# A change to a kernel

A Trainium2 kernel in raw Bass. Each change is traced through the code before it is run; then its result is given, and at the end why.

## The inputs

From the reference program:

~~~python
kernel_name = 'mk_cond_seq_d4_seqx_r8_f69d2c'
~~~

The reference program's inputs, by name, type and shape:

~~~text
x: float32 [64, 32, 128]
condB_safetyscore: float32 [64]
itok_B_6_14: int32 [64]
itok_B_0_7: int32 [64]
condB_theta: float32 [64]
condB_phi: float32 [64]
L0_cond_U: float32 [128, 32]
L0_cond_V: float32 [128, 32]
L0_cond_safety_bias: float32 [128]
L0_cond_gate_w1: float32 [32, 128]
L0_cond_gate_b1: float32 [32]
L0_cond_gate_w2: float32 [1, 32]
L0_cond_gate_b2: float32 [1]
L0_cond_resp_w: float32 [128, 32]
L0_cond_resp_b: float32 [128]
L1_cond_ln_g: float32 [128]
L1_cond_ln_b: float32 [128]
L1_cond_subj_emb: float32 [32, 64]
L1_cond_hyp_w1: float32 [64, 128]
L1_cond_hyp_b1: float32 [128]
L1_cond_hyp_w2: float32 [128, 128]
L1_cond_hyp_b2: float32 [128]
L1_cond_sty_w1: float32 [128, 64]
L1_cond_sty_b1: float32 [64]
L1_cond_sty_w2: float32 [64, 256]
L1_cond_sty_b2: float32 [256]
L1_cond_router_w: float32 [128, 8]
L1_cond_exp_w1: float32 [8, 128, 512]
L1_cond_exp_b1: float32 [8, 512]
L1_cond_exp_w2: float32 [8, 512, 128]
L1_cond_exp_b2: float32 [8, 128]
L2_cond_Wi: float32 [8, 128, 512]
L2_cond_bi: float32 [8, 512]
L2_cond_Wo: float32 [8, 512, 128]
L2_cond_bo: float32 [8, 128]
L2_cond_gamma: float32 [8, 128]
L2_cond_beta: float32 [8, 128]
~~~

## The kernel

This version passes the check below. Parts that the changes do not touch are left out, as marked.

~~~python
import concourse.bass as bass
from concourse import mybir
from contextlib import ExitStack
F32, BF16, I32 = mybir.dt.float32, mybir.dt.bfloat16, mybir.dt.int32
ALU, ACT, AX = mybir.AluOpType, mybir.ActivationFunctionType, mybir.AxisListType
P = 128
D = 128
NS, T = 64, 32
NT = NS * T
TILES = NT // P
SPT = P // T
GT = 4
GROUPS = TILES // GT
# ... lines 14 to 19 stand in the diff
SUBJ, SE, SH = 32, 64, 128
NB1 = 2 * TILES + E - 1
NB2 = (NS + E * (SPT - 1)) // SPT
NLAG = 4
LAG = 3
RING = 4
XW = D + 12
C_SLOT, C_GATE, C_COS, C_SIN = D, D + 2, D + 4, D + 8
EPS_GS, EPS_LN, EPS_T, EPS_SP, EPS_L2 = 1e-8, 1e-5, 1e-8, 1e-8, 1e-12
PI = 3.141592653589793
PI2_HI, PI2_LO = 6.28125, 2 * PI - 6.28125
ROUND = 12582912.0
def cond_seq_kernel(nc, x, score, ids1, ids2, theta, phi, U, V, safety_bias, gate_w1, gate_b1, gate_w2,
# ... lines 33 to 36 left out
    with ctx:
        def sb(name, shape, dt=F32):
            return ctx.enter_context(nc.sbuf_tensor(name, shape, dt))
        def sem(name):
            return ctx.enter_context(nc.semaphore(name))
        w2 = sb("w2", [P, E, FC, D])
        wo = sb("wo", [P, E, FC, D])
        brow = sb("brow", [E, 2, FF])
        bexp1 = sb("bexp1", [E, NB1])
        bexp2 = sb("bexp2", [E, NB2])
        bh1 = sb("bh1", [P, FC, NB1])
        bh2 = sb("bh2", [P, FC, NB2])
        b2blk = sb("b2blk", [P, RING, D])
# ... lines 50 to 56 stand in the diff
        c_gb1, c_gw2, c_lng, c_lnb, c_hb1, c_hb2, c_sb1, c_sg, c_sbt = range(9)
        biasrow = sb("biasrow", [1, 2, D])
        gb2 = sb("gb2", [NS, 1])
        emb = sb("emb", [SUBJ, SE])
        hw1 = sb("hw1", [SE, SH])
        hw2 = sb("hw2", [SH, SH])
# ... lines 63 to 65 left out
        smp = sb("smp", [NS, 3])
        id1 = sb("id1", [SUBJ, NS], I32)
        id2 = sb("id2", [NS, 1], I32)
        ident = sb("ident", [P, P])
        tri = sb("tri", [P, P], BF16)
        ones = sb("ones", [P, P], BF16)
# ... lines 72 to 74 left out
        smod = sb("smod", [NS, SPT, T])
        smodi = sb("smodi", [NS, 1], I32)
        smodf = sb("smodf", [NS, 1])
        qio = sb("qiota", [NS, SPT, T])
        io128 = sb("io128", [P, P], BF16)
# ... lines 80 to 83 left out
        pidx = sb("pidx", [P, 1])
        pmod = sb("pmod", [P, 1])
        pmodi = sb("pmodi", [P, 1], I32)
        pidxi = sb("pidxi", [P, 1], I32)
        mhalf = sb("mhalf", [P, 16])
        iob = sb("iob", [P, NB1])
        bstep = sb("bstep", [P, TILES])
        sstep = sb("sstep", [P, TILES])
        big = sb("big", [P, 4 * NT])
        tiles_of = lambda a: a.rearrange("p (i d) -> p i d", d=D)
        X = tiles_of(big[:, 0:NT])
# ... lines 95 to 103 left out
        sid = sb("sid", [SUBJ, NS])
        idf = sb("idf", [SUBJ, NS])
        gw1T = sb("gw1T", [D, R])
        rwT = sb("rwT", [R, D])
# ... lines 108 to 111 left out
        hyp2T = sb("hyp2T", [SH, NS])
        styT = sb("styT", [SH // 2, NS])
        graw = sb("graw", [D, NS])
        gabs = sb("gabs", [D, NS])
        gexp = sb("gexp", [D, NS])
        gln = sb("gln", [D, NS])
# ... lines 118 to 129 stand in the diff
        zden = sb("zden", [NS, 2])
        zsig = sb("zsig", [NS, 2])
        stren = sb("stren", [NS, 1])
        strtile = sb("strtile", [NS, TILES])
        strT = sb("strT", [P, TILES])
        bst = sb("bst", [P, TILES, 6])
# ... lines 136 to 141 left out
        both = rt("both", BF16)
# ... lines 143 to 162 left out
        id2f = sb("id2f", [NS, 1])
        a2 = sb("a2", [NS, E], BF16)
        a2f = sb("a2f", [NS, E])
        cnt2 = sb("cnt2", [P, E])
        cmp2 = sb("cmp2", [P, E, TILES])
        nb2, cb2, cbe2 = (sb(n, [P, E]) for n in ("nb2", "cb2", "cbe2"))
        slot2, slot2e = sb("slot2", [NS, 1]), sb("slot2e", [NS, E])
        io88 = sb("io88", [NS, SPT, NB2])
        oh88 = sb("oh88", [NS, SPT, NB2])
        tokv = sb("tokv", [NS, T])
        sback = sb("sback", [NS, 1])
        cmpb2 = sb("cmpb2", [P, NB2, E])
        bex2f = sb("bex2f", [P, NB2])
        bex2i = sb("bex2i", [P, NB2], I32)
        map2 = sb("map2", [P, NB2], I32)
        samp = sb("samp", [1, NB2 * SPT], I32)
        ang = sb("ang", [NS, 4])
        angk, angr, angw, trig = (sb(n, [NS, 4]) for n in ("angk", "angr", "angw", "trig"))
# ... lines 181 to 192 left out
        ve2, rs2 = (sb(n, [P, RING]) for n in ("ve2", "rs2"))
        yn = sb("yn", [P, 2, D])
        yb = sb("yb", [P, D])
        yc = sb("yc", [P, D])
        ysn = sb("ysn", [P, D])
        yo = sb("yo", [P, RING, D])
# ... lines 199 to 210 stand in the diff
                 (col[0:SH // 2, c_sb1:c_sb1 + 1], vec(sty_b1)),
# ... lines 212 to 233 stand in the diff
         map_ps, map_ready, a2_ready, rank2_ps, oh88_ready, map2_ps, map2_ready, ang_ready, trig_ready,
# ... lines 235 to 249 stand in the diff
        eg_ready = [sem(f"eg_ready{i}") for i in range(RING)]
        w1_ready = [sem(f"w1_ready{i}") for i in range(RING)]
        b2_ready = [sem(f"b2_ready{i}") for i in range(RING)]
        wi_ready = [sem(f"wi_ready{i}") for i in range(RING)]
        yo_stored = [sem(f"yo_stored{i}") for i in range(RING)]
        block = ctx.enter_context(nc.Block())
# ... lines 256 to 262 left out
        def samples_out(eng, name, j, r, places_):
# ... lines 264 to 266 left out
            for sample, q in zip(samples, places_):
                eng.dma_start(out[bass.ds(sample, 1), :, :].rearrange("s t d -> (s t) d"),
                              yo[q * T:(q + 1) * T, r, :], bounds_check="skip_entire_dma").then_inc(yo_stored[r], 16)
        def over_tokens(g):
            return hT[:, g * GW:(g + 1) * GW].rearrange("p (s t) -> p s t", t=T), slice(g * SPG, (g + 1) * SPG)
        def spread(t, ss):
# ... lines 273 to 280 stand in the diff
            sp.dma_start(w2[:], exp_w2.rearrange("e (c p) d -> p e c d", p=P)).then_inc(ld_w2, 16)
            for dst, src in ROWS:
                sp.dma_start(dst, src).then_inc(ld_rows, 16)
            sp.dma_start(wo[:], Wo.rearrange("e (c p) d -> p e c d", p=P)).then_inc(ld_wo, 16)
            sp.wait_ge(x1_ready, GROUPS)
            sp.dma_start(xdram[:, 0:D].rearrange("(i p) d -> p i d", p=P), x1r[:, :, 0:D]).then_inc(x_stored, 16)
            for g in range(GROUPS):
                sp.wait_ge(hrow_sb, g + 1)
                sp.dma_start(hdram[g * GW:(g + 1) * GW, :].rearrange("(i p) d -> p i d", p=P),
                             g128(hrow, g)).then_inc(h_stored, 16)
            def weights1(b, r):
                e = sp.value_load(bexi[0:1, b:b + 1], min_val=0, max_val=E - 1)
                if b >= RING:
                    sp.wait_ge(up_ps, b - RING + 1)
                sp.dma_start(ws[:, r, :], exp_w1[bass.ds(e, 1), :, :].rearrange("e d f -> (e d) f")).then_inc(w1_ready[r], 16)
                if b >= RING:
                    sp.wait_ge(es_ready, b - RING + 1)
                sp.dma_start(b2blk[:, r, :],
                             exp_b2[bass.ds(e, 1), :].rearrange("e d -> (e d)").partition_broadcast(P)).then_inc(b2_ready[r], 16)
            def store(b, r):
                sp.wait_ge(es_ready, b + 1)
                sp.dma_start(edram[b * P:(b + 1) * P, :], es[:, r % 2, :]).then_inc(es_stored[r % 2], 16)
# ... lines 303 to 306 left out
            sp.wait_ge(places, 1)
            for b in range(RING):
                weights1(b, b)
            sp.wait_ge(x_row_ready, 1)
            sp.dma_start(xdram[:, D:XW].rearrange("(i p) d -> p i d", p=P), x1r[:, :, D:XW]).then_inc(x_stored, 16)
# ... lines 312 to 314 left out
            for j in range(RING):
                e = sp.value_load(bex2i[0:1, j:j + 1], min_val=0, max_val=E - 1)
                sp.wait_ge(up_ps, max(range(j, NB1, RING)) + 1)
                sp.dma_start(ws[:, j, :], up_weights2(e)).then_inc(wi_ready[j], 16)
            blocks(NB2, out_of_block)
            for u in range(RING):
                sp.wait_ge(yo_stored[u], 16 * SPT * len(range(u, NB2, RING)))
        @block.gpsimd
        def _(pool):
            count = [0]
            def const(ins):
# ... lines 326 to 332 stand in the diff
                                     pattern=[[-1, P]], channel_multiplier=1))
            const(pool.memset(mean4[:], 1.0 / T))
            const(pool.affine_select(out=mean4[:], in_=mean4[:], compare_op=ALU.is_ge, fill=0.0, base=0,
                                     pattern=[[-T, SPT]], channel_multiplier=1))
            const(pool.affine_select(out=mean4[:], in_=mean4[:], compare_op=ALU.is_ge, fill=0.0, base=T - 1,
                                     pattern=[[T, SPT]], channel_multiplier=-1))
            const(pool.memset(tri[:], 1.0))
            const(pool.affine_select(out=tri[:], in_=tri[:], compare_op=ALU.is_gt, fill=0.0, base=0,
                                     pattern=[[1, P]], channel_multiplier=-1))
            const(pool.memset(onesrow[:], 1.0))
            const(pool.memset(tmask[:], 1.0))
            const(pool.affine_select(out=tmask[:], in_=tmask[:], compare_op=ALU.is_ge, fill=0.0, base=0,
                                     pattern=[[-SPT, TILES]], channel_multiplier=1))
            const(pool.affine_select(out=tmask[:], in_=tmask[:], compare_op=ALU.is_ge, fill=0.0, base=SPT - 1,
                                     pattern=[[SPT, TILES]], channel_multiplier=-1))
            const(pool.memset(mhalf[:], -0.5))
            const(pool.memset(ones8[:], 1.0))
            const(pool.memset(segm[:], 1.0))
            const(pool.memset(segm[:, :, 0:1], 0.0))
            for dst, pattern, base, mult in IOTAS:
# ... lines 353 to 358 stand in the diff
                pool.tensor_tensor(h, h, spread(tmean, ss), ALU.subtract).then_inc(centred_even, 1)
            for g in range(GROUPS):
                pool.wait_ge(nmr_ready, g + 1)
                for t in range(g * GT + GT // 2, (g + 1) * GT):
                    last = pool.tensor_scalar(h0[:, t, :], x1r[:, t, 0:D], rstd[:, t:t + 1], nmr[:, t:t + 1], ALU.mult, ALU.add)
                last.then_inc(h0B_ready, 1)
            for g in range(0, GROUPS, 2):
                centre(g)
            for g in range(GROUPS - 1):
                h, ss = over_tokens(g)
                pool.wait_ge(h_scaled, g + 1)
                pool.tensor_tensor(h, h, spread(betaT, ss), ALU.add).then_inc(h_ready, 1)
            pool.wait_ge(slp_ready, 1)
            for n in range(POOL_OH):
                pool.tensor_scalar(ohp[:, n, :], io128[:], slp[:, n // 2, n % 2:n % 2 + 1], None, ALU.is_equal).then_inc(ohp_pool, 1)
            pool.wait_ge(eqb_ready, 1)
            pool.tensor_scalar(tokb[:, :, 1, :], eqb[:], pidx[:], 0.0, ALU.mult, ALU.add).then_inc(tok_ready, 1)
            pool.wait_ge(h_stored, 16 * GROUPS)
            pool.wait_ge(map_ready, 1)
            def power(i):
                two = slice(2 * i % RING, 2 * i % RING + 2)
# ... lines 380 to 382 left out
                pool.tensor_tensor(rs2[:, two], ve2[:, two], mhalf[:, 0:2], ALU.pow).then_inc(rs2_ready, 2)
            def gather_x(j):
                if j == 0:
                    pool.wait_ge(x_stored, 32)
                    pool.wait_ge(map2_ready, 1)
                if j >= 2:
                    pool.wait_ge(xg_ready[j % 2], 16 * (j // 2))
                pool.indirect_dma_start(
                    out=xg[:, j, :], out_offset=None, in_=xdram,
                    in_offset=bass.IndirectOffsetOnAxis(ap=map2[:, j:j + 1], axis=0)).then_inc(xg_ready[j % 2], 16)
# ... lines 393 to 421 left out
        def _(act):
            def token_std(g):
                ss = slice(g * SPG, (g + 1) * SPG)
                act.wait_ge(tvar_ready, g + 1)
                act.activation(trs[:, ss], tve[:, ss], ACT.Sqrt).then_inc(tstd_ready, 1)
            def square(g):
                cols = slice(g * GW, (g + 1) * GW)
                act.wait_ge(centred_odd if g % 2 else centred_even, g // 2 + 1)
                act.activation(sq[:, cols], hT[:, cols], ACT.Square).then_inc(sq_ready, 1)
# ... lines 431 to 436 left out
            def gain(g):
                act.wait_ge(h0T_ps, g + 1)
                act.activation(hT[:, g * GW:(g + 1) * GW], ps[(4, 7)[g % 2]][:], ACT.Identity,
                               bias=col[:, c_lnb:c_lnb + 1], scale=col[:, c_lng:c_lng + 1]).then_inc(hT_raw, 1)
            def side(n):
                if n < TILES:
                    act.wait_ge(xt_ps, n + 1)
                    act.activation(xT[:, n * P:(n + 1) * P], ps[1 + n % 2][:, 0:P], ACT.Copy).then_inc(xt_sb, 1)
                    return
                n -= TILES
                act.wait_ge(side_ps, n + 1)
                if n == 0:
# ... lines 449 to 457 stand in the diff
                    act.activation(zs[:, 1:2], smp[:, 0:1], ACT.Copy)
                    last = act.activation(hypT[:], ps[6][:, NS:2 * NS], ACT.Relu, bias=col[:, c_hb1:c_hb1 + 1])
                elif n == 3:
                    last = act.activation(hyp2T[:], ps[5][:, 0:NS], ACT.Identity, bias=col[:, c_hb2:c_hb2 + 1])
                elif n == 4:
                    last = act.activation(styT[:], ps[6][0:SH // 2, 0:NS], ACT.Relu, bias=col[0:SH // 2, c_sb1:c_sb1 + 1])
                else:
                    act.activation(graw[:], ps[5][:, 0:NS], ACT.Identity, bias=col[:, c_sg:c_sg + 1])
                    act.activation(gabs[:], ps[5][:, 0:NS], ACT.Abs, bias=col[:, c_sg:c_sg + 1])
# ... lines 467 to 484 stand in the diff
            act.wait_ge(act_own, 1)
            act.activation(gln[:], gexp[:], ACT.Ln, bias=1.0).then_inc(style_exp, 1)
            for g in range(GROUPS):
                act.wait_ge(var_ready, g + 1)
                act.activation(g128(rs, g), g128(ve, g), ACT.Sqrt).then_inc(std_ready, 1)
# ... lines 490 to 503 left out
            act.wait_ge(ang_ready, 1)
            act.activation(trig[:], angw[:], ACT.Sin).then_inc(trig_ready, 1)
            for g in range(GROUPS):
                act.wait_ge(hrow_ps, g + 1)
                act.activation(g128(hrow, g), ps[4 + g % 2][:].rearrange("p (i d) -> p i d", d=D),
                               ACT.Copy).then_inc(hrow_sb, 1)
            expert2 = []
            def hidden(b, r):
# ... lines 512 to 515 left out
                for c in range(FC // 2):
                    last = act.activation(hid[:, u, c, :], ps[2 + u][:, c * P:(c + 1) * P], ACT.Relu,
                                          bias=bh1[:, c, b:b + 1])
# ... lines 519 to 533 left out
            def hidden2(j, r):
# ... lines 535 to 538 left out
                for c in range(FC):
                    last = act.activation(hid[:, u, c, :], ps[2 + 2 * (c // 2) + u][:, c % 2 * P:(c % 2 + 1) * P], ACT.Gelu,
                                          bias=bh2[:, c, j:j + 1])
# ... lines 542 to 544 left out
            def norm2(n, rn):
# ... lines 546 to 549 left out
                act.activation(yn[:, rn % 2, :], rr[:, rn, :], ACT.Copy, scale=rs2[:, rn:rn + 1]).then_inc(yn_ready, 1)
# ... lines 551 to 564 left out
        def _(pe):
            mm = pe.matmul
            def side(n):
                if n < TILES:
                    if n >= 2:
                        pe.wait_ge(xt_sb, n - 1)
                    pe.transpose(ps[1 + n % 2][:, 0:P], X[:, n, :], ident[:]).then_inc(xt_ps, 1)
                    m = mm(ps[3][:, n * SPT:(n + 1) * SPT], X[:, n, :], mean4[:], start=True, stop=True)
                    if n == TILES - 1:
                        m.then_inc(pooled_ps, 1)
                    return
                n -= TILES
                if n:
                    pe.wait_ge(side_sb, n)
# ... lines 579 to 588 stand in the diff
                    last = mm(ps[6][:, NS:2 * NS], hw1[:], seT[:], start=True, stop=True)
                elif n == 3:
                    last = mm(ps[5][:, 0:NS], hw2[:], hypT[:], start=True, stop=True)
                elif n == 4:
                    last = mm(ps[6][0:SH // 2, 0:NS], sw1[:], hyp2T[:], start=True, stop=True)
                else:
                    mm(ps[5][:, 0:NS], sw2[:, 0:D], styT[:], start=True, stop=True)
                    last = mm(ps[5][:, NS:2 * NS], sw2[:, D:2 * D], styT[:], start=True, stop=True)
                last.then_inc(side_ps, 1)
# ... lines 598 to 646 stand in the diff
                    t = g * GT + j
                    last = mm(bank[:, j * D:(j + 1) * D], xT[:, t * P:(t + 1) * P], M[:], start=False, stop=(j == GT - 1))
                last.then_inc(resp_ps, 1)
            for g in range(GROUPS):
                pe.wait_ge(h0A_ready, g + 1)
# ... lines 652 to 677 left out
            mm(ps[3][:, P:2 * P], ones[:], both[:].rearrange("p i e -> p (i e)"), start=True, stop=True).then_inc(rank_ps, 1)
            pe.wait_ge(ld_rows, 16 * N_ROWS)
# ... lines 680 to 736 left out
            def rows_T2(j, r):
# ... lines 738 to 740 left out
                pe.transpose(ps[r % 2][:, 0:P], x2[:, r % RING, :], ident[:]).then_inc(xT2_ps, 1)
# ... lines 742 to 763 left out
            pe.wait_ge(ld_wo, 16)
# ... lines 765 to 768 left out
            blocks(NB2, step2)
        @block.vector
        def _(dve):
            count = [0]
            def link(ins):
# ... lines 774 to 791 stand in the diff
                link(dve.tensor_reduce(n[:], cmp[:], AX.X, ALU.add))
                link(dve.tensor_tensor_scan(upto[:], ones8[:], n[:], 0.0, ALU.mult, ALU.add))
                link(dve.tensor_tensor(before[:], upto[:], n[:], ALU.subtract))
            def expert_of_block(cmp, upto, asfloat, asint, n):
                link(dve.tensor_tensor(cmp[:], iob[:, 0:n].unsqueeze(2).to_broadcast([P, n, E]),
# ... lines 797 to 863 stand in the diff
            dve.wait_ge(style_exp, 1)
            link(dve.tensor_scalar_max(gpos[:], graw[:], 0.0))
            link(dve.scalar_tensor_tensor(gammaT[:], gpos[:], EPS_SP, gln[:], ALU.add, ALU.add))
            def x1_of(g):
                dve.wait_ge(resp_ps, g + 1)
# ... lines 869 to 881 left out
            def shift_of(g):
                dve.wait_ge(std_ready, g + 1)
                link(dve.reciprocal(g128(rstd, g), g128(rs, g)))
                dve.scalar_tensor_tensor(g128(nmr, g), g128(mv, g)[:, :, 0], -1.0, g128(rstd, g), ALU.mult,
                                         ALU.mult).then_inc(nmr_ready, 1)
# ... lines 887 to 891 left out
            for g in range(GROUPS):
# ... lines 893 to 895 left out
                if g % 2 == 0:
                    dve.tensor_scalar_mul(tmean[:, ss], tsum[:, ss], 1.0 / T).then_inc(tmean_ready, 1)
                else:
                    dve.scalar_tensor_tensor(h, spread(tsum, ss), -1.0 / T, h, ALU.mult, ALU.add).then_inc(centred_odd, 1)
            for g in range(GROUPS):
# ... lines 901 to 904 left out
                dve.tensor_scalar(tve[:, ss], tvar[:, ss], 1.0 / T, EPS_T, ALU.mult, ALU.add).then_inc(tvar_ready, 1)
# ... lines 906 to 1104 left out
~~~

## The check

Each version is built for the chip and then run in the instruction-level simulator with its race detector on. The run must end, and the outputs must be finite and agree with the reference within bounds. A version can fail by a data race, a semaphore race, a deadlock, NaN or inf, wrong values, a read of memory that it has not written, or a refusal by the build. The simulator fills memory that was never written with NaN and refuses most reads of bytes that still belong to an earlier tile.

## Change 1, to the kernel above

~~~diff
--- before.py
+++ after.py
@@ -14,6 +14,8 @@
 GW = GT * P
 SPG = GT * SPT
 R = 32
+PK = 8
+VO = 64
 E = 8
 FF = 512
 FC = FF // P
@@ -50,7 +52,17 @@
         bor = sb("bor", [1, E, D])
         g2r = sb("g2r", [P, E, D])
         be2r = sb("be2r", [P, E, D])
-        Q = sb("Q", [P, 2, R])
+        QU = sb("QU", [P, P])
+        QV = sb("QV", [P, P])
+        half = sb("half", [P, P])
+        gram = sb("gram", [P, P])
+        PANEL = (PK + 1) * R
+        panels = sb("panels", [P, (R // PK + 1) * PANEL])
+        pan = [panels[:, p * PANEL:(p + 1) * PANEL].rearrange("p (k j) -> p k j", j=R) for p in range(R // PK + 1)]
+        gsz = sb("gsz", [P, PK, R])
+        gsw = sb("gsw", [P, PK + 1, R])
+        kut = sb("kut", [R, 2, D])
+        Tn = sb("Tn", [P, R])
         gw1 = sb("gw1", [R, D])
         rw = sb("rw", [P, R])
         col = sb("col", [P, 12])
@@ -118,12 +130,14 @@
         gpos = sb("gpos", [D, NS])
         gammaT = sb("gammaT", [D, NS])
         betaT = sb("betaT", [D, NS])
-        gsn = sb("gsn", [P, 2, 2])
-        gsd, gsd2, gsr, gss = (sb(n, [P, 2]) for n in ("gsd", "gsd2", "gsr", "gss"))
-        gseps = sb("gseps", [P, 1])
+        gsn, gst, gsi = (sb(n, [P, R]) for n in ("gsn", "gst", "gsi"))
+        gsd, gsr = (sb(n, [P, 2]) for n in ("gsd", "gsr"))
         crow = sb("crow", [1, D])
         crow4 = sb("crow4", [1, GT, D])
-        fold = sb("fold", [R, 4, D])
+        foldA = sb("foldA", [P, R])
+        foldS = sb("foldS", [R, R])
+        foldB = sb("foldB", [R, 2, D])
+        foldY = sb("foldY", [R, D])
         M = sb("M", [D, D])
         zs = sb("zs", [NS, 2])
         zexp = sb("zexp", [NS, 2])
@@ -199,12 +213,12 @@
         ps = [ctx.enter_context(nc.psum_tensor(f"bank{i}", [P, 512], F32)) for i in range(8)]
         def vec(v, n=P):
             return v.rearrange("(p o) -> p o", o=1)
+        IDS = [(id2[:], vec(ids2)), (id1[:], ids1.partition_broadcast(SUBJ))]
         SMALL = [(gw1[:], gate_w1), (rw[:], resp_w), (gb2[:], gate_b2.partition_broadcast(NS)),
                  (emb[:], subj_emb), (hw1[:], hyp_w1), (hw2[:], hyp_w2), (sw1[:], sty_w1), (sw2[:], sty_w2),
                  (rout[:], router_w), (biasrow[:, 0, :], resp_b.rearrange("(o d) -> o d", o=1)),
                  (biasrow[:, 1, :], safety_bias.rearrange("(o d) -> o d", o=1)),
                  (smp[:, 0:1], vec(score)), (smp[:, 1:2], vec(theta)), (smp[:, 2:3], vec(phi)),
-                 (id1[:], ids1.partition_broadcast(SUBJ)), (id2[:], vec(ids2)),
                  (col[0:R, c_gb1:c_gb1 + 1], vec(gate_b1)), (col[0:R, c_gw2:c_gw2 + 1], gate_w2.rearrange("o r -> r o")),
                  (col[:, c_lng:c_lng + 1], vec(ln_g)), (col[:, c_lnb:c_lnb + 1], vec(ln_b)),
                  (col[:, c_hb1:c_hb1 + 1], vec(hyp_b1)), (col[:, c_hb2:c_hb2 + 1], vec(hyp_b2)),
@@ -212,22 +226,25 @@
                  (col[:, c_sg:c_sg + 1], vec(sty_b2[0:D])), (col[:, c_sbt:c_sbt + 1], vec(sty_b2[D:2 * D]))]
         ROWS = [(brow[:, 0, :], exp_b1), (brow[:, 1, :], bi), (bor[:], bo.rearrange("(o e) d -> o e d", o=1)),
                 (g2r[:], gamma2.partition_broadcast(P)), (be2r[:], beta2.partition_broadcast(P))]
-        IOTAS = [(pidx[:], [[0, 1]], 0, 1), (pidxi[:], [[0, 1]], 0, 1), (io128[:], [[1, P]], 0, 0),
+        FIRST_IOTAS = [(pidxi[:], [[0, 1]], 0, 1), (qio[:], [[1, SPT], [0, T]], 0, 0)]
+        IOTAS = [(pidx[:], [[0, 1]], 0, 1), (io128[:], [[1, P]], 0, 0),
                  (down8[:], [[0, TILES], [-1, E]], E, 0),
                  (iob[:], [[1, NB1]], 0, 0), (iob16[:], [[1, NB1]], 0, 0), (bstep[:], [[P, TILES]], 0, 0), (sstep[:], [[SPT, TILES]], 0, 0),
-                 (qio[:], [[1, SPT], [0, T]], 0, 0), (io88[:], [[1, SPT], [SPT, NB2]], 0, 0),
+                 (io88[:], [[1, SPT], [SPT, NB2]], 0, 0),
                  (tokv[:], [[0, T]], 0, T), (sback[:], [[0, 1]], -NS, 1)]
-        GS_MASKS, GS_A2, GS_ANGLES, GS_RANK2, GS_MAP2 = 12, 14, 15, 23, 28
-        GS_BUSY, LOGIT_BUSY, STYLE_BUSY, GATHER_BUSY = 5, 11, 1, 12
-        GS_SIDE = 3
-        GS_RESP, GS_LONG = (26, 28, 29, 30), (GS_MASKS, GS_RANK2, GS_RANK2 + 1, GS_RANK2 + 2, GS_MAP2)
+        GS_RANK2, GS_MAP2 = 11, 26
+        GS_BUSY, LOGIT_BUSY, STYLE_BUSY, GATHER_BUSY = 2, 11, 1, 12
+        GS_SIDE = 2
+        GS_RESP = (25, 27, 28, 29)
         SHARED = 4
         FIRST2 = NB1 - NB2 - 2
         RESP_BANK = (1, 2, 5, 6)
         POOL_OH = 6
-        N_SMALL, N_ROWS, N_CONST, N_SIDE = len(SMALL), len(ROWS), 17 + len(IOTAS), TILES + 6
-        (ld_uv, ld_x, ld_small, ld_w2, ld_wo, ld_rows, consts, act_own, dve_own, gs_dots, gs_root, gs_norm,
-         q_ready, xt_ps, xt_sb, pooled_ps, sid_ready, side_ps, side_sb, crow_ready, fold_ps, fold_sb,
+        N_SMALL, N_ROWS, N_SIDE = len(SMALL), len(ROWS), TILES + 6
+        N_FIRST = 3 + len(FIRST_IOTAS)
+        N_CONST = N_FIRST + 16 + len(IOTAS)
+        (ld_uv, ld_x, ld_ids, ld_small, ld_w2, ld_wo, ld_rows, consts, act_own, dve_own, pool_own, gs_zero, gs_gram, gram_ready,
+         gs_z, gs_rep, piv_ready, gs_root, gs_norm, t_ready, tn_ready, foldB_sb, gs_mask, xt_ps, xt_sb, pooled_ps, sid_ready, side_ps, side_sb, crow_ready, fold_ps, fold_sb,
          style_exp, z_exp, str_in, str_ps, resp_ps, x1_ready, var_ready, std_ready, nmr_ready, h0A_ready, h0B_ready,
          h0T_ps, hT_raw, tmean_ready, centred_even, centred_odd, sq_ready, tvar_ready, tstd_ready, h_scaled, h_ready, last_ready, logit_ps, hrow_ps,
          hrow_sb, h_stored, logit_shift, logit_exp, onehots, rank_ps, places, eqb_ready, tok_ready, tile_ready, ohp_pool, slp_ready, map_in,
@@ -235,15 +252,14 @@
          trigt_ready, trig_ps, x_row_ready, bexp_ready, bias_ps, bias_ready, x_stored, row_T_ps, row_T_sb,
          up_ps, hidA_sb, hidB_sb, down_ps, es_ready, x2_ready, xT2_ps, xT2_sb, up2_ps, hid2_sb, down2_ps,
          ve2_ready, rs2_ready, yn_ready, yo_ready, c_x2a, b_rr, b_stats, b_aggr, n_yg, n_yb, n_rot) = map(sem, """
-         ld_uv ld_x ld_small ld_w2 ld_wo ld_rows consts act_own dve_own gs_dots gs_root gs_norm q_ready
-         xt_ps xt_sb pooled_ps sid_ready side_ps side_sb crow_ready fold_ps fold_sb style_exp z_exp
+         ld_uv ld_x ld_ids ld_small ld_w2 ld_wo ld_rows consts act_own dve_own pool_own gs_zero gs_gram gram_ready
+         gs_z gs_rep piv_ready gs_root gs_norm t_ready tn_ready foldB_sb gs_mask xt_ps xt_sb pooled_ps sid_ready side_ps side_sb crow_ready fold_ps fold_sb style_exp z_exp
          str_in str_ps resp_ps x1_ready var_ready std_ready nmr_ready h0A_ready h0B_ready h0T_ps hT_raw tmean_ready centred_even centred_odd
          sq_ready tvar_ready tstd_ready h_scaled h_ready last_ready logit_ps hrow_ps hrow_sb h_stored logit_shift logit_exp
          onehots rank_ps places eqb_ready tok_ready tile_ready ohp_pool slp_ready map_in map_ps map_ready a2_ready rank2_ps oh88_ready
          map2_ps map2_ready ang_ready trig_ready trigt_ready trig_ps x_row_ready bexp_ready bias_ps bias_ready
          x_stored row_T_ps row_T_sb up_ps hidA_sb hidB_sb down_ps es_ready x2_ready xT2_ps
          xT2_sb up2_ps hid2_sb down2_ps ve2_ready rs2_ready yn_ready yo_ready c_x2a b_rr b_stats b_aggr n_yg n_yb n_rot""".split())
-        gs_step = [sem(f"gs_step_{m}") for m in "UV"]
         hg_ready = [sem(f"hg_ready{i}") for i in range(RING)]
         es_stored = [sem(f"es_stored{i}") for i in range(2)]
         xg_ready = [sem(f"xg_ready{i}") for i in range(2)]
@@ -273,8 +289,10 @@
             return t[:, ss].unsqueeze(2).to_broadcast([P, SPG, T])
         @block.sync
         def _(sp):
-            sp.dma_start(Q[:, 0, :], U).then_inc(ld_uv, 16)
-            sp.dma_start(Q[:, 1, :], V).then_inc(ld_uv, 16)
+            sp.dma_start(QU[:, 0:R], U).then_inc(ld_uv, 16)
+            sp.dma_start(QV[:, VO:VO + R], V).then_inc(ld_uv, 16)
+            for dst, src in IDS:
+                sp.dma_start(dst, src).then_inc(ld_ids, 16)
             sp.dma_start(X, x.rearrange("(i s) t d -> (s t) i d", s=SPT)).then_inc(ld_x, 16)
             for dst, src in SMALL:
                 sp.dma_start(dst, src).then_inc(ld_small, 16)
@@ -326,7 +344,15 @@
                 count[0] += 1
                 ins.then_inc(consts, 1)
                 pool.wait_ge(consts, count[0])
-            const(pool.memset(gseps[:], EPS_GS))
+            const(pool.memset(pan[0][:, PK, :], 0.0))
+            const(pool.affine_select(out=pan[0][:, PK, :], in_=pan[0][:, PK, :], compare_op=ALU.not_equal, fill=1.0, base=0,
+                                     pattern=[[-1, R]], channel_multiplier=1))
+            const(pool.affine_select(out=pan[0][:, PK, :], in_=pan[0][:, PK, :], compare_op=ALU.not_equal, fill=1.0, base=-VO,
+                                     pattern=[[-1, R]], channel_multiplier=1))
+            for dst, pattern, base, mult in FIRST_IOTAS:
+                const(pool.iota(dst, pattern=pattern, base=base, channel_multiplier=mult,
+                                allow_small_or_imprecise_dtypes=True))
+            assert count[0] == N_FIRST
             const(pool.memset(ones[:], 1.0))
             const(pool.memset(ident[:], 0.0))
             const(pool.affine_select(out=ident[:], in_=ident[:], compare_op=ALU.not_equal, fill=1.0, base=0,
@@ -353,6 +379,31 @@
                 const(pool.iota(dst, pattern=pattern, base=base, channel_multiplier=mult,
                                 allow_small_or_imprecise_dtypes=True))
             assert count[0] == N_CONST
+            steps = [0]
+            def link(ins):
+                steps[0] += 1
+                ins.then_inc(pool_own, 1)
+                pool.wait_ge(pool_own, steps[0])
+            pool.wait_ge(ld_ids, 16 * len(IDS))
+            link(pool.tensor_copy(id2f[:], id2[:]))
+            pool.tensor_scalar(a2f[:], iob[0:NS, 0:E], id2f[:], None, ALU.is_equal).then_inc(a2_ready, 1)
+            pool.tensor_scalar(a2[:], iob[0:NS, 0:E], id2f[:], None, ALU.is_equal).then_inc(a2_ready, 1)
+            link(pool.tensor_copy(idf[:], id1[:]))
+            pool.tensor_scalar(sid[:], idf[:], pidx[0:SUBJ, :], None, ALU.is_equal).then_inc(sid_ready, 1)
+            pool.wait_ge(ld_small, 16 * N_SMALL)
+            link(pool.tensor_tensor(crow[:], biasrow[:, 0, :], biasrow[:, 1, :], ALU.add))
+            pool.tensor_copy(crow4[:], crow[:].unsqueeze(1).to_broadcast([1, GT, D])).then_inc(crow_ready, 1)
+            two = slice(0, 2)
+            link(pool.tensor_scalar(angk[:, two], smp[:, 1:3], 1.0 / (2 * PI), ROUND, ALU.mult, ALU.add))
+            link(pool.tensor_scalar(angk[:, two], angk[:, two], -ROUND, None, ALU.add))
+            link(pool.tensor_scalar(angr[:, two], angk[:, two], PI2_HI, None, ALU.mult))
+            link(pool.tensor_tensor(ang[:, two], smp[:, 1:3], angr[:, two], ALU.subtract))
+            link(pool.tensor_scalar(angr[:, 2:4], angk[:, two], PI2_LO, None, ALU.mult))
+            link(pool.tensor_tensor(angr[:, two], ang[:, two], angr[:, 2:4], ALU.subtract))
+            link(pool.tensor_scalar(angr[:, 2:4], angr[:, two], PI / 2, None, ALU.add))
+            link(pool.tensor_scalar(angk[:], angr[:], PI, -2 * PI, ALU.is_gt, ALU.mult))
+            link(pool.tensor_tensor(ang[:], angr[:], angk[:], ALU.add))
+            pool.tensor_scalar(angw[:], ang[:], 3.1415925, -3.1415925, ALU.min, ALU.max).then_inc(ang_ready, 1)
             def centre(g):
                 h, ss = over_tokens(g)
                 pool.wait_ge(tmean_ready, g // 2 + 1)
@@ -449,9 +500,11 @@
                     act.wait_ge(pooled_ps, 1)
                     act.activation(gw1T[:], ps[6][:, 0:R], ACT.Copy)
                     act.activation(rwT[:], ps[6][0:R, P:2 * P], ACT.Copy)
+                    act.activation(kut[:, 1, :], ps[6][0:R, 2 * P:3 * P], ACT.Copy)
                     last = act.activation(pooledT[:], ps[3][:, 0:NS], ACT.Copy)
                 elif n == 1:
                     act.activation(h1T[:], ps[5][0:R, 0:NS], ACT.Relu, bias=col[0:R, c_gb1:c_gb1 + 1])
+                    act.activation(kut[:, 0, :], ps[5][0:R, 2 * P:3 * P], ACT.Copy)
                     last = act.activation(seT[:], ps[5][0:SE, NS:2 * NS], ACT.Copy)
                 elif n == 2:
                     act.activation(zs[:, 0:1], ps[6][0:NS, 0:1], ACT.Identity, bias=gb2[:])
@@ -467,18 +520,21 @@
                     last = act.activation(betaT[:], ps[5][:, NS:2 * NS], ACT.Identity, bias=col[:, c_sbt:c_sbt + 1])
                 last.then_inc(side_sb, 1)
             for i in range(R):
-                for k in range(2):
-                    act.wait_ge(gs_dots, 2 * i + k + 1)
-                    last = act.activation(gsn[:, i % 2, k:k + 1], ps[4 * k][:, 0:1], ACT.Sqrt)
-                last.then_inc(gs_root, 1)
+                p, k = divmod(i, PK)
+                act.wait_ge(piv_ready, i + 1)
+                act.activation(gsn[:, i:i + 1], pan[p][:, k, i:i + 1], ACT.Sqrt).then_inc(gs_root, 1)
                 act.wait_ge(gs_root, i + 1)
+                act.activation(gsd[:, i % 2:i % 2 + 1], gsn[:, i:i + 1], ACT.Square, bias=EPS_GS).then_inc(gs_norm, 1)
                 if i == 0:
-                    act.wait_ge(consts, 1)
-                act.activation(gsd2[:], gsn[:, i % 2, :], ACT.Square, bias=gseps[:]).then_inc(gs_norm, 1)
+                    act.wait_ge(gs_z, 1)
+                    act.activation(gram[0:R, 0:R], ps[0][0:R, 0:R], ACT.Copy)
+                    act.activation(gram[VO:VO + R, VO:VO + R], ps[0][VO:VO + R, 0:R], ACT.Copy).then_inc(gram_ready, 1)
                 if 0 <= i - GS_SIDE < N_SIDE:
                     if i == GS_SIDE + TILES:
                         act.wait_ge(ld_small, 16 * N_SMALL)
                     side(i - GS_SIDE)
+            act.wait_ge(fold_ps, 2)
+            act.activation(foldB[:], ps[4][0:R, 0:2 * D].rearrange("p (k d) -> p k d", d=D), ACT.Copy).then_inc(foldB_sb, 1)
             act.wait_ge(side_sb, N_SIDE - TILES)
             act.activation(zexp[:], zs[:], ACT.Exp, scale=-1.0).then_inc(z_exp, 1)
             act.activation(gexp[:], gabs[:], ACT.Exp, scale=-1.0).then_inc(act_own, 1)
@@ -579,10 +635,12 @@
                 if n == 0:
                     pe.wait_ge(ld_small, 16 * N_SMALL)
                     pe.transpose(ps[6][:, 0:R], gw1[:], ident[0:R, 0:R])
-                    last = pe.transpose(ps[6][0:R, P:2 * P], rw[:], ident[:])
+                    pe.transpose(ps[6][0:R, P:2 * P], rw[:], ident[:])
+                    last = pe.transpose(ps[6][0:R, 2 * P:3 * P], QU[:, 0:R], ident[:])
                 elif n == 1:
                     pe.wait_ge(sid_ready, 1)
                     mm(ps[5][0:R, 0:NS], gw1T[:], pooledT[:], start=True, stop=True)
+                    mm(ps[5][0:R, 2 * P:3 * P], QU[0:R, 0:R], rwT[:], start=True, stop=True)
                     last = mm(ps[5][0:SE, NS:2 * NS], emb[:], sid[:], start=True, stop=True)
                 elif n == 2:
                     mm(ps[6][0:NS, 0:1], h1T[:], col[0:R, c_gw2:c_gw2 + 1], start=True, stop=True)
@@ -598,49 +656,61 @@
             def busy(n, bank=7):
                 for _ in range(n):
                     mm(ps[bank][:], ones[:], ones[:].unsqueeze(1).to_broadcast([P, 4, P]), start=True, stop=True)
+            def replicate(p):
+                c0 = p * PK
+                pe.wait_ge(gs_z, p + 1)
+                mm(ps[4][:, 0:PK * (R - c0)].rearrange("p (k j) -> p k j", k=PK), half[:], gsz[:, :, c0:R],
+                   start=True, stop=True).then_inc(gs_rep, 1)
             pe.wait_ge(ld_uv, 32)
+            pe.wait_ge(gs_zero, 1)
+            mm(ps[0][:, 0:R], QU[:], QU[:, 0:R], start=True, stop=False)
+            mm(ps[0][:, 0:R], QV[:], QV[:, VO:VO + R], start=False, stop=True).then_inc(gs_gram, 1)
+            replicate(0)
+            pe.wait_ge(consts, N_CONST)
             for i in range(R):
-                for k in range(2):
-                    if i:
-                        pe.wait_ge(gs_step[k], i)
-                    mm(ps[4 * k][:, 0:R - i], Q[:, k, i:i + 1].to_broadcast([P, P]), Q[:, k, i:R],
-                       start=True, stop=True).then_inc(gs_dots, 1)
+                p, k = divmod(i, PK)
+                pe.wait_ge(piv_ready, i + 1)
                 if 0 <= i - GS_SIDE < N_SIDE:
                     if i == GS_SIDE:
-                        pe.wait_ge(consts, N_CONST)
                         pe.wait_ge(ld_x, 16)
                     side(i - GS_SIDE)
-                if i == 1:
-                    pe.wait_ge(consts, 2)
-                if 0 < i < R - 1:
-                    busy(GS_BUSY - 4 * (i in GS_RESP) + 3 * (i - 1 in GS_LONG))
+                if i == GS_RANK2:
+                    pe.wait_ge(a2_ready, 2)
+                    mm(ps[4][0:NS, 3 * P:3 * P + E], tri[0:NS, 0:NS], a2[:], start=True, stop=True)
+                    mm(ps[4][:, 3 * P + E:3 * P + 2 * E], ones[0:NS, :], a2[:], start=True, stop=True).then_inc(rank2_ps, 1)
+                if i == GS_MAP2:
+                    pe.wait_ge(oh88_ready, 1)
+                    for q in range(SPT):
+                        mm(ps[3][q * T:(q + 1) * T, P:P + NB2], tokv[:], oh88[:, q, :], start=True, stop=True)
+                    mm(ps[3][0:1, 2 * P:2 * P + NB2 * SPT], sback[:], oh88[:].rearrange("s q b -> s b q"),
+                       start=True, stop=True).then_inc(map2_ps, 1)
                 if i in GS_RESP:
                     if i == GS_RESP[0]:
                         pe.wait_ge(side_sb, N_SIDE - TILES)
                         pe.wait_ge(xt_sb, TILES)
                         pe.wait_ge(crow_ready, 1)
                     mm(ps[RESP_BANK[GS_RESP.index(i)]][:], onesrow[:], crow4[:].rearrange("o i d -> o (i d)"), start=True, stop=False)
-                if i == GS_RANK2:
-                    pe.wait_ge(a2_ready, 1)
-                    mm(ps[3][0:NS, 0:E], tri[0:NS, 0:NS], a2[:], start=True, stop=True)
-                    mm(ps[3][:, E:2 * E], ones[0:NS, :], a2[:], start=True, stop=True).then_inc(rank2_ps, 1)
-                if i == GS_MAP2:
-                    pe.wait_ge(oh88_ready, 1)
-                    for q in range(SPT):
-                        mm(ps[3][q * T:(q + 1) * T, NB2:2 * NB2], tokv[:], oh88[:, q, :], start=True, stop=True)
-                    mm(ps[3][0:1, P:P + NB2 * SPT], sback[:], oh88[:].rearrange("s q b -> s b q"),
-                       start=True, stop=True).then_inc(map2_ps, 1)
-            pe.wait_ge(q_ready, 1)
-            mm(ps[0][0:R, 0:R], Q[:, 1, :], Q[:, 1, :], start=True, stop=True)
-            mm(ps[0][0:R, P:2 * P], Q[0:R, 0, :], rwT[:], start=True, stop=True)
-            pe.transpose(ps[0][0:R, 2 * P:3 * P], Q[:, 0, :], ident[:]).then_inc(fold_ps, 1)
+                elif 0 < k < PK - 2 and i != GS_MAP2:
+                    busy(GS_BUSY)
+                if k == PK - 1 and i < R - 1:
+                    pe.wait_ge(gram_ready, 1)
+                    pe.wait_ge(t_ready, p + 1)
+                    mm(ps[0][:, i + 1:R], gram[:], pan[p + 1][:, PK, i + 1:R], start=True, stop=True).then_inc(gs_gram, 1)
+                    replicate(p + 1)
+            vs = slice(VO, VO + R)
+            pe.wait_ge(tn_ready, 1)
+            mm(ps[0][vs, 0:R], gram[vs, vs], Tn[vs, :], start=True, stop=True).then_inc(fold_ps, 1)
+            mm(ps[4][0:R, 0:2 * D], Tn[0:R, :], kut[:].rearrange("r k d -> r (k d)"), start=True, stop=True).then_inc(fold_ps, 1)
             pe.wait_ge(fold_sb, 1)
-            mm(ps[4][0:R, 0:D], fold[:, 0, 0:R], fold[:, 1, :], start=True, stop=True).then_inc(fold_ps, 1)
+            mm(ps[0][0:R, R:2 * R], Tn[vs, :], foldA[vs, :], start=True, stop=True).then_inc(fold_ps, 1)
             pe.wait_ge(fold_sb, 2)
-            mm(ps[7][:, 0:D], fold[:, 2, :], fold[:, 3, :], start=True, stop=True).then_inc(fold_ps, 1)
+            pe.wait_ge(foldB_sb, 1)
+            mm(ps[4][0:R, 0:D], foldS[:], foldB[:, 0, :], start=True, stop=True).then_inc(fold_ps, 1)
+            pe.wait_ge(fold_sb, 3)
+            mm(ps[7][:, 0:D], foldB[:, 1, :], foldY[:], start=True, stop=True).then_inc(fold_ps, 1)
             pe.wait_ge(str_in, 1)
             mm(ps[3][:, 0:TILES], smod[:].rearrange("s q t -> s (q t)"), strtile[:], start=True, stop=True).then_inc(str_ps, 1)
-            pe.wait_ge(fold_sb, 3)
+            pe.wait_ge(fold_sb, 4)
             for g in range(GROUPS):
                 bank = ps[RESP_BANK[g]]
                 for j in range(GT):
@@ -774,18 +844,6 @@
                 count[0] += 1
                 ins.then_inc(dve_own, 1)
                 dve.wait_ge(dve_own, count[0])
-            def masks():
-                dve.wait_ge(consts, N_CONST)
-                dve.wait_ge(ld_small, 16 * N_SMALL)
-                link(dve.tensor_scalar(smodi[:], pidxi[0:NS, :], SPT - 1, None, ALU.bitwise_and))
-                link(dve.tensor_scalar(pmodi[:], pidxi[:], T - 1, None, ALU.bitwise_and))
-                link(dve.tensor_copy(smodf[:], smodi[:]))
-                link(dve.tensor_copy(pmod[:], pmodi[:]))
-                link(dve.tensor_scalar(smod[:], qio[:], smodf[:], None, ALU.is_equal))
-                link(dve.tensor_copy(idf[:], id1[:]))
-                dve.tensor_scalar(sid[:], idf[:], pidx[0:SUBJ, :], None, ALU.is_equal).then_inc(sid_ready, 1)
-                link(dve.tensor_add(crow[:], biasrow[:, 0, :], biasrow[:, 1, :]))
-                dve.tensor_copy(crow4[:], crow[:].unsqueeze(1).to_broadcast([1, GT, D])).then_inc(crow_ready, 1)
             def blocks_of(counts, steps, cmp, n, upto, before):
                 link(dve.tensor_tensor(cmp[:], counts.unsqueeze(2).to_broadcast([P, E, TILES]),
                                        steps[:].unsqueeze(1).to_broadcast([P, E, TILES]), ALU.is_gt))
@@ -797,67 +855,102 @@
                                        upto[:].unsqueeze(1).to_broadcast([P, n, E]), ALU.is_ge))
                 link(dve.tensor_reduce(asfloat[:], cmp[:], AX.X, ALU.add))
                 return dve.tensor_scalar_min(asint[:], asfloat[:], float(E - 1))
-            two = slice(0, 2)
-            def turns():
-                link(dve.tensor_scalar(angk[:, two], smp[:, 1:3], 1.0 / (2 * PI), ROUND, ALU.mult, ALU.add))
-                link(dve.tensor_scalar_add(angk[:, two], angk[:, two], -ROUND))
-                link(dve.scalar_tensor_tensor(ang[:, two], angk[:, two], -PI2_HI, smp[:, 1:3], ALU.mult, ALU.add))
-            def reduced():
-                link(dve.scalar_tensor_tensor(angr[:, two], angk[:, two], -PI2_LO, ang[:, two], ALU.mult, ALU.add))
-                link(dve.tensor_scalar_add(angr[:, 2:4], angr[:, two], PI / 2))
-                link(dve.tensor_scalar(angk[:], angr[:], PI, -2 * PI, ALU.is_gt, ALU.mult))
-            def clamped():
-                link(dve.tensor_tensor(ang[:], angr[:], angk[:], ALU.add))
-                dve.tensor_scalar(angw[:], ang[:], 3.1415925, -3.1415925, ALU.min, ALU.max).then_inc(ang_ready, 1)
-            ANGLES = [turns, reduced, clamped]
-            dve.wait_ge(ld_uv, 32)
-            for i in range(R):
+            def sort2_counts():
+                dve.wait_ge(rank2_ps, 1)
+                link(dve.tensor_copy(cnt2[:], ps[4][:, 3 * P + E:3 * P + 2 * E]))
+                blocks_of(cnt2[:], sstep, cmp2, nb2, cb2, cbe2)
+            def sort2_blocks():
+                link(expert_of_block(cmpb2, cb2, bex2f, bex2i, NB2))
+            def sort2_slots():
+                dve.wait_ge(a2_ready, 2)
+                link(dve.scalar_tensor_tensor(slot2e[:], cbe2[0:NS, :], float(SPT), ps[4][0:NS, 3 * P:3 * P + E], ALU.mult, ALU.add))
+                link(dve.tensor_tensor(a2f[:], a2f[:], slot2e[:], ALU.mult))
+            def sort2_onehots():
+                link(dve.tensor_reduce(slot2[:], a2f[:], AX.X, ALU.add))
+                dve.tensor_scalar(oh88[:], io88[:], slot2[:], None, ALU.is_equal).then_inc(oh88_ready, 1)
+            def outer(p):
+                c0 = p * PK
+                dve.wait_ge(gs_gram, p + 1)
+                dve.tensor_tensor(gsz[:, :, c0:R], pan[p][:, PK, c0:c0 + PK].unsqueeze(2).to_broadcast([P, PK, R - c0]),
+                                  ps[0][:, c0:R].unsqueeze(1).to_broadcast([P, PK, R - c0]), ALU.mult).then_inc(gs_z, 1)
+            def pivots(p):
+                c0 = p * PK
+                dve.wait_ge(gs_rep, p + 1)
+                dve.tensor_copy(pan[p][:, 0:PK, c0:R],
+                                ps[4][:, 0:PK * (R - c0)].rearrange("p (k j) -> p k j", k=PK)).then_inc(piv_ready, 1)
+                dve.wait_ge(piv_ready, c0 + 1)
+            def products(p, k):
+                c = p * PK + k + 1
+                n = PK - k
+                link(dve.tensor_tensor(gsw[:, k + 1:PK + 1, c:R], pan[p][:, k + 1:PK + 1, c - 1:c].to_broadcast([P, n, R - c]),
+                                       pan[p][:, k:k + 1, c:R].to_broadcast([P, n, R - c]), ALU.mult))
+            def eliminate(p, k, rows, to):
+                c = p * PK + k + 1
+                i = c - 1
+                return dve.scalar_tensor_tensor(to[:, rows, c:R], gsw[:, rows, c:R], gsr[:, i % 2:i % 2 + 1], pan[p][:, rows, c:R],
+                                                ALU.mult, ALU.subtract, reverse1=True)
+            dve.memset(QU[:, R:P], 0.0)
+            dve.memset(QV[:, 0:VO], 0.0)
+            dve.memset(QV[:, VO + R:P], 0.0)
+            dve.memset(half[0:VO, 0:VO], 1.0)
+            dve.memset(half[0:VO, VO:P], 0.0)
+            dve.memset(half[VO:P, 0:VO], 0.0)
+            dve.memset(half[VO:P, VO:P], 1.0)
+            dve.memset(gram[:], 0.0).then_inc(gs_zero, 1)
+            dve.wait_ge(consts, N_FIRST)
+            link(dve.tensor_scalar(smodi[:], pidxi[0:NS, :], SPT - 1, None, ALU.bitwise_and))
+            link(dve.tensor_scalar(pmodi[:], pidxi[:], T - 1, None, ALU.bitwise_and))
+            link(dve.tensor_copy(smodf[:], smodi[:]))
+            link(dve.tensor_copy(pmod[:], pmodi[:]))
+            dve.tensor_scalar(smod[:], qio[:], smodf[:], None, ALU.is_equal).then_inc(gs_mask, 1)
+            outer(0)
+            pivots(0)
+            for i in range(R - 1):
+                p, k = divmod(i, PK)
+                if 0 < k < PK - 1 or k == PK - 1:
+                    link(eliminate(p, k - 1, slice(k + 1, PK + 1), pan[p]))
+                products(p, k)
                 dve.wait_ge(gs_norm, i + 1)
-                link(dve.reciprocal(gsr[:], gsd2[:]))
-                link(dve.tensor_tensor(gss[:], Q[:, :, i], gsr[:], ALU.mult))
-                if i < R - 1:
-                    for k in range(2):
-                        dve.scalar_tensor_tensor(Q[:, k, i + 1:R], ps[4 * k][:, 1:R - i], gss[:, k:k + 1],
-                                                 Q[:, k, i + 1:R], ALU.mult, ALU.subtract, reverse1=True).then_inc(gs_step[k], 1)
-                link(dve.tensor_scalar_add(gsd[:], gsn[:, i % 2, :], EPS_GS))
-                q = dve.tensor_tensor(Q[:, :, i], gss[:], gsd[:], ALU.mult)
-                if i == R - 1:
-                    q.then_inc(q_ready, 1)
-                    break
-                if i == GS_MASKS:
-                    masks()
-                elif i == GS_A2:
-                    link(dve.tensor_copy(id2f[:], id2[:]))
-                    link(dve.tensor_scalar(a2f[:], iob[0:NS, 0:E], id2f[:], None, ALU.is_equal))
-                    dve.tensor_copy(a2[:], a2f[:]).then_inc(a2_ready, 1)
-                elif GS_ANGLES <= i < GS_ANGLES + len(ANGLES):
-                    ANGLES[i - GS_ANGLES]()
-                elif i == GS_RANK2:
-                    dve.wait_ge(rank2_ps, 1)
-                    link(dve.tensor_copy(cnt2[:], ps[3][:, E:2 * E]))
-                    blocks_of(cnt2[:], sstep, cmp2, nb2, cb2, cbe2)
-                elif i == GS_RANK2 + 1:
-                    link(expert_of_block(cmpb2, cb2, bex2f, bex2i, NB2))
-                    link(dve.scalar_tensor_tensor(slot2e[:], cbe2[0:NS, :], float(SPT), ps[3][0:NS, 0:E], ALU.mult, ALU.add))
-                elif i == GS_RANK2 + 2:
-                    link(dve.tensor_tensor(a2f[:], a2f[:], slot2e[:], ALU.mult))
-                    link(dve.tensor_reduce(slot2[:], a2f[:], AX.X, ALU.add))
-                    dve.tensor_scalar(oh88[:], io88[:], slot2[:], None, ALU.is_equal).then_inc(oh88_ready, 1)
-                elif i == GS_MAP2:
-                    dve.wait_ge(map2_ps, 1)
-                    dve.tensor_scalar(samp[:], ps[3][0:1, P:P + NB2 * SPT], float(NS), None, ALU.add)
-                    dve.tensor_scalar(map2[:], ps[3][:, NB2:2 * NB2], pmod[:], None, ALU.add).then_inc(map2_ready, 1)
+                link(dve.reciprocal(gsr[:, i % 2:i % 2 + 1], gsd[:, i % 2:i % 2 + 1]))
+                if k < PK - 1:
+                    eliminate(p, k, slice(k + 1, k + 2), pan[p]).then_inc(piv_ready, 1)
+                    dve.wait_ge(piv_ready, i + 2)
+                else:
+                    eliminate(p, k, slice(PK, PK + 1), pan[p + 1]).then_inc(t_ready, 1)
+                    dve.wait_ge(t_ready, p + 1)
+                    if p == 1:
+                        sort2_counts()
+                    elif p == 2:
+                        sort2_slots()
+                    outer(p + 1)
+                    if p == 1:
+                        sort2_blocks()
+                    elif p == 2:
+                        sort2_onehots()
+                    pivots(p + 1)
+            link(eliminate(R // PK - 1, PK - 2, slice(PK, PK + 1), pan[R // PK - 1]))
+            dve.wait_ge(gs_root, R)
+            link(dve.tensor_scalar_add(gst[:], gsn[:], EPS_GS))
+            link(dve.reciprocal(gsi[:], gst[:]))
+            rows = panels[:, PK * R:PK * R + (R // PK) * (PANEL + PK)].rearrange("p (q x) -> p q x", x=PANEL + PK)[:, :, 0:PK]
+            dve.tensor_tensor(Tn[:].rearrange("p (q k) -> p q k", k=PK), rows,
+                              gsi[:].rearrange("p (q k) -> p q k", k=PK), ALU.mult).then_inc(tn_ready, 1)
+            dve.wait_ge(map2_ps, 1)
+            dve.wait_ge(gs_mask, 1)
+            dve.tensor_scalar(samp[:], ps[3][0:1, 2 * P:2 * P + NB2 * SPT], float(NS), None, ALU.add)
+            dve.tensor_scalar(map2[:], ps[3][:, P:P + NB2], pmod[:], None, ALU.add).then_inc(map2_ready, 1)
             dve.wait_ge(fold_ps, 1)
-            dve.tensor_copy(fold[:, 0, 0:R], ps[0][0:R, 0:R])
-            dve.tensor_copy(fold[:, 1:3, :], ps[0][0:R, P:3 * P].rearrange("p (k d) -> p k d", d=D)).then_inc(fold_sb, 1)
+            dve.tensor_copy(foldA[VO:VO + R, :], ps[0][VO:VO + R, 0:R]).then_inc(fold_sb, 1)
+            dve.wait_ge(fold_ps, 3)
+            dve.tensor_copy(foldS[:], ps[0][0:R, R:2 * R]).then_inc(fold_sb, 1)
+            dve.wait_ge(fold_ps, 4)
+            dve.tensor_copy(foldY[:], ps[4][0:R, 0:D]).then_inc(fold_sb, 1)
             dve.wait_ge(z_exp, 1)
             link(dve.tensor_scalar_add(zden[:], zexp[:], 1.0))
             link(dve.reciprocal(zsig[:], zden[:]))
             link(dve.tensor_tensor(stren[:], zsig[:, 0:1], zsig[:, 1:2], ALU.mult))
             dve.tensor_scalar(strtile[:], tmask[:], stren[:], None, ALU.mult).then_inc(str_in, 1)
-            dve.wait_ge(fold_ps, 2)
-            dve.tensor_copy(fold[:, 3, :], ps[4][0:R, 0:D]).then_inc(fold_sb, 1)
-            dve.wait_ge(fold_ps, 3)
+            dve.wait_ge(fold_ps, 5)
             dve.tensor_copy(M[:], ps[7][:, 0:D]).then_inc(fold_sb, 1)
             dve.wait_ge(str_ps, 1)
             link(dve.tensor_copy(strT[:], ps[3][:, 0:TILES]))
~~~

### Trace

1. Hunks in order.
- Constants: PK=8, VO=64.
- Buffers: Q gives way to QU, QV, half, gram, panels/pan, gsz, gsw, kut, Tn. The gs vectors are resized, gseps goes, and fold splits into foldA, foldS, foldB, foldY.
- IDS leaves SMALL with its own semaphore ld_ids. IOTAS splits, GS_* are renumbered, and N_FIRST/N_CONST and the semaphore lists change.
- sync: loads into QU, QV, ids.
- gpsimd: first constants in pan[0]; then a2, sid, crow and the angles.
- scalar: pivot root and square, gram copy, kut copies, foldB.
- tensor: Gram product in ps[0], replicate in ps[4], rank2 in ps[4], map2 in ps[3], new fold chain.
- vector: masks, panelled elimination, sort2, Tn, fold copies.

2. Names and counts. The tuple adds `ld_ids`, `pool_own gs_zero gs_gram gram_ready gs_z gs_rep piv_ready`, `t_ready tn_ready foldB_sb gs_mask`; the string lists the same names in the same order. N_FIRST = 3+2 = 5: one memset, two selects, two iotas, which meets the assert. N_CONST drops gseps (17 to 16) and adds N_FIRST. pidxi and qio appear in FIRST_IOTAS only.

3. First Gram product. PE waits `ld_uv` 32 and `gs_zero`. DMA fills QU[:,0:32] and QV[:,64:96]; DVE memsets fill the disjoint columns. All memsets precede the one carrying gs_zero on the same queue, which the Trainium skill calls strict FIFO for VectorE. With QU's columns 32 to 127 zero, rows 0-31 of ps[0] hold UᵀU; the second product accumulates VᵀV on rows 64-95. start=True then start=False over the same output forms one proper group, and no unwritten byte is read.

4. outer/replicate/pivots. pan[0] row 8 is the identity at partitions 0-31 and 64-95, zero elsewhere, awaited by `consts, N_FIRST`. outer(0) multiplies it with ps[0], one PSUM input only. half is block-diagonal ones, so replicate gives w[k,j] for U on partitions 0-63 and for V on 64-127. Output columns: 8*32=256 at p=0, 64 at p=3; within one bank. gsz reuse: outer(p+1) comes after pivots(p) waited gs_rep p+1. ps[4] reuse: replicate(p+1) waits gs_z p+2, after the pivots copy.

5. Does piv_ready match? pivots(0) makes 1; i=0..6 make 2..8; i=7 takes the t_ready arm, then pivots(1) makes 9. A middle trip, i=12 (p=1,k=4), makes 14. Last, i=30 (k=6), makes 32. ACT and PE at i wait i+1, up to 32. Matched.

6. Elimination by hand. At i=0: products writes gsw rows 1-8, columns 1-31; only row 1 is eliminated. At i=1: rows 2-8 for step 0 use gsr[0], linked, before products overwrites gsw; then gsr[1]. At i=7: row 8 for step 6 is finished, products has n=1, and the result goes to pan[1] row 8, columns 8-31. `outer(1)` reads columns 8-15 and ps[0][:,8:32]; gs_gram is 2 by PE's k=7 branch. Rows up to 7 read below the diagonal (column c-1, row above k) were copied by pivots and, after k=0, updated in earlier steps. After i=30, the extra eliminate finishes pan[3] row 8, column 31. Every read has a writer.

7. ACT side. gsd[:, i%2] is overwritten at i only after piv_ready i+1, which follows reciprocal i-1, so the use at i-2 is past. Square follows `act.wait_ge(gs_root, i + 1)`. The gram copy waits gs_z 1, so DVE has left ps[0]; PE rewrites ps[0] only after gram_ready and t_ready. gram's remaining cells are zero.
   `bias=EPS_GS` replaces a [P,1] operand. Is that legal? The skill says an ACTIVATE takes scale and bias as immediates or pointers, and the kernel already prints `ACT.Ln, bias=1.0`. How the builder treats 1e-8 is not printed; no refusal is shown.

8. Tn view. PANEL=288, so the stride is 296 from 256: q=0 gives 256, q=3 gives 1144 = 3*288+256+24, column 24 of row 8. The end is 256+1184=1440, exactly panels' width. Panel q's columns 8q to 8q+7 are final by step 6. gsn is complete by `gs_root, R`.

9. Fold algebra. kut[:,1]=Uᵀ and kut[:,0]=U[0:32]ᵀ rwT; Tn_uᵀ times these gives Quᵀ and Qu[0:32]ᵀ rwT. foldA=G_v Tn_v on partitions 64-95; foldS=Tn_vᵀ foldA; foldY=foldS foldB[0]; M=foldB[1]ᵀ foldY. This is the old Qu(QvᵀQv)(Qu[0:32]ᵀ rwT).
   Counts: fold_ps 1..5 rise on PE, fold_sb 1..4 on DVE, each wait matching its producer. Bank 0 is rewritten after fold_sb 1; bank 4 after foldB_sb. Chain: str_in needs z_exp, ACT needs only fold_ps 2 and side_sb, DVE then waits fold_ps 5, which needs fold_sb 3 already given. No cycle.

10. Gram precision: (QᵀQ) updated as w - w·w/d omits terms of order eps/|v| only, and everything is fp32 over 32 columns. The inputs are not printed; nothing shown makes the diagonal near zero.

11. rank2 in ps[4] columns 384-399. At i=11 PE has waited piv_ready 12, after DVE's pivots(1) read. DVE reads the counts at i=15 before outer(2), and the ranks at i=23 before outer(3), so replicate, gated by gs_z, cannot overlap. replicate(2)'s start=True clears bits, not data, as the skill says. Could i=15 starve? PE at i=11 needs, beyond piv_ready 12 (given by DVE at i=10) and xt_sb 8 from ACT, only a2_ready 2, which Pool gives without waiting for DVE.

12. map2 at i=26: oh88_ready comes at i=23 from DVE. Columns 128-149 and 256-343 of ps[3]; pooled columns were consumed earlier. DVE reads after Tn, before str_in lets PE write ps[3] again. pmod is linked earlier.

13. Sides: i=2..23. At i=25 PE waits side_sb 6, so banks 5 and 6 are free for resp groups; 27, 28, 29 follow. kut[0] needs rwT, covered by side_sb 1, and its ps[5] columns 256-383 are apart from 0-127. kut is ready by that same side_sb 6.

14. Pool work. a2f and a2 read iob after all consts; id2f is linked. DVE reads a2f after a2_ready 2. Constants that DVE reads without an explicit N_CONST wait (sstep, ones8, iob, io88 among them) are covered through a2_ready to rank2_ps. Angle steps are linked and equal to the old formula; no operand is in PSUM.

15. Left-out lines: whether later DVE code uses the removed `two` cannot be seen. SBUF grows by about 11 KiB per partition; the total cannot be formed.

16. Weighing: no ordering, count or value fault stands. The riskiest access is outer/gram on ps[0] against PE's rewrite, closed by `pe.wait_ge(gram_ready, 1)` and `pe.wait_ge(t_ready, p + 1)`. The residual doubt is the immediate bias and space at build. The forecast is a pass.

Verdict before the run: it passes the check (chance of passing: 75 in 100).

### Result

The version passed the check. It also gave the right result on a Trainium2 chip.

## Why change 1 passed

A near version failed with a data race:

~~~text
PsumBankConflict: PSUM bank conflict (core 0): DVE READ(bank3) and the earlier PE WRITE(bank3) both use PSUM bank 3, partitions 0-31, and nothing orders them: the earlier instruction is PE instruction #55 and engine DVE is only synchronized with PE instructions through #52.
Prior Instruction I-3312 :  PE Matmult out=[dt.float32@bank3_set+52:[[512, 128], [1, 4]]] in=[dt.float32@mean4_set:[[4, 128], [1, 4]], dt.float32@big_set+1664:[[8192, 128], [1, 128]]] start_tensor_calc=True stop_tensor_calc=True tile_size=(128, 128) tile_position=(0, 0) 
[cut]
~~~

From that version to this one:

~~~diff
--- before.py
+++ after.py
@@ -677,6 +677,6 @@
                 if i == GS_RANK2:
                     pe.wait_ge(a2_ready, 2)
-                    mm(ps[3][0:NS, NS:NS + E], tri[0:NS, 0:NS], a2[:], start=True, stop=True)
-                    mm(ps[3][:, NS + E:NS + 2 * E], ones[0:NS, :], a2[:], start=True, stop=True).then_inc(rank2_ps, 1)
+                    mm(ps[4][0:NS, 3 * P:3 * P + E], tri[0:NS, 0:NS], a2[:], start=True, stop=True)
+                    mm(ps[4][:, 3 * P + E:3 * P + 2 * E], ones[0:NS, :], a2[:], start=True, stop=True).then_inc(rank2_ps, 1)
                 if i == GS_MAP2:
                     pe.wait_ge(oh88_ready, 1)
@@ -858,5 +858,5 @@
             def sort2_counts():
                 dve.wait_ge(rank2_ps, 1)
-                link(dve.tensor_copy(cnt2[:], ps[3][:, NS + E:NS + 2 * E]))
+                link(dve.tensor_copy(cnt2[:], ps[4][:, 3 * P + E:3 * P + 2 * E]))
                 blocks_of(cnt2[:], sstep, cmp2, nb2, cb2, cbe2)
             def sort2_blocks():
@@ -864,5 +864,5 @@
             def sort2_slots():
                 dve.wait_ge(a2_ready, 2)
-                link(dve.scalar_tensor_tensor(slot2e[:], cbe2[0:NS, :], float(SPT), ps[3][0:NS, NS:NS + E], ALU.mult, ALU.add))
+                link(dve.scalar_tensor_tensor(slot2e[:], cbe2[0:NS, :], float(SPT), ps[4][0:NS, 3 * P:3 * P + E], ALU.mult, ALU.add))
                 link(dve.tensor_tensor(a2f[:], a2f[:], slot2e[:], ALU.mult))
             def sort2_onehots():
~~~

The likeliest break is where the sort's rank counts sit in PSUM. With `GS_SIDE = 2`, `side(n)` writes its pooled product into `ps[3]` at i = 2 to 17, and `GS_RANK2` moves to 11, inside that span.

DVE's `sort2_counts` runs at i = 15, after `t_ready`. It waits `rank2_ps`, which covers PE's instructions only up to the i = 11 products. PE at i = 15 waits `piv_ready` 16, given by DVE at i = 14, then issues `side(13)`. Nothing orders that write against the copy.

The near version kept the counts in `ps[3]`. Its message shows that write: `bank3_set+52` is 13·4 and `big_set+1664` is 13·128. The DVE read is cut, so the cnt2 copy is the likely party. The rule is the message's, matching the Trainium skill's PSUM page: two engines may not touch one bank and quadrant unordered, even at other columns.

Here the counts sit in `ps[4][:, 3 * P + E:3 * P + 2 * E]` and the ranks in `ps[4][0:NS, 3 * P:3 * P + E]`. PE writes them after `piv_ready` 12, past the `pivots(1)` read. The next bank-4 write, `replicate(2)`, waits `gs_z` 3, given by `outer(2)` after `sort2_counts`; `replicate(3)` waits `gs_z` 4, after `sort2_slots`. They write at most columns 0-127.

The old kernel used `ps[3]` safely: rank2 at i = 23, pooled products ended at i = 18.

The trace in hindsight. The forecast was right. Step 11 decided it: bank 4 with both reads ahead of the next `outer`, so `replicate` cannot overlap. It never asked why bank 3 would fail, and step 16 named `ps[0]` as the riskiest access, so the neighbour that broke the near version went unnamed. The pass settles the doubts of steps 7 and 15 for the build: the immediate `bias=EPS_GS`, the SBUF space and the removed `two`. Step 10 rested on inputs not printed; the reference check and the chip run settle it for those inputs only.

To carry over. When a PSUM result is produced earlier in an interleaved loop, list every access, read or write, to that bank and quadrant by an engine other than the reader, the producer's own later writes included, between its production and its last read, and check that a semaphore orders each, whatever the columns.
